# A change to a kernel

A Trainium2 kernel in raw Bass for eight cores. Each change is traced through the code before it is run; then its result is given, and at the end why.

## The inputs

The reference program's inputs, by name, type and shape, before any split over the cores:

~~~text
x: float32 [8, 256, 128]
ctx_1024: float32 [8, 512, 128]
mask_BxS2_bk1: bool [8, 512]
L0_xattn_Wq: float32 [128, 128]
L0_xattn_bq: float32 [128]
L0_xattn_Wk: float32 [128, 128]
L0_xattn_bk: float32 [128]
L0_xattn_Wv: float32 [128, 128]
L0_xattn_bv: float32 [128]
L0_xattn_Wo: float32 [128, 128]
L0_xattn_bo: float32 [128]
L0_xattn_w1: float32 [64, 3]
L0_xattn_b1: float32 [64]
L0_xattn_w2: float32 [64, 64]
L0_xattn_b2: float32 [64]
L0_xattn_w3: float32 [1, 64]
L0_xattn_b3: float32 [1]
L0_ffn_rms_w: float32 [128]
L0_ffn_gate_w: float32 [8, 128]
L0_ffn_W1: float32 [8, 128, 512]
L0_ffn_b1: float32 [8, 512]
L0_ffn_W2: float32 [8, 512, 128]
L0_ffn_b2: float32 [8, 128]
L1_xattn_Wq: float32 [128, 512]
L1_xattn_Wkv: float32 [128, 1024]
L1_xattn_Wo: float32 [512, 128]
L1_xattn_ln_x_g: float32 [128]
L1_xattn_ln_x_b: float32 [128]
L1_xattn_ln_l_g: float32 [128]
L1_xattn_ln_l_b: float32 [128]
L1_xattn_ln_o_g: float32 [128]
L1_xattn_ln_o_b: float32 [128]
L1_ffn_router_w: float32 [128, 8]
L1_ffn_expert_bias: float32 [8]
L1_ffn_w1: float32 [8, 128, 128]
L1_ffn_w2: float32 [8, 128, 128]
L1_ffn_w3: float32 [8, 128, 128]
L1_ffn_sw1: float32 [128, 128]
L1_ffn_sw2: float32 [128, 128]
L1_ffn_sw3: float32 [128, 128]
~~~

## The kernel

This version passes the check below. Parts that the changes do not touch are left out, as marked.

~~~python
from contextlib import ExitStack
import numpy as np
import concourse.bass as bass
from concourse import mybir
F32 = mybir.dt.float32
F32R = mybir.dt.float32r
BF16 = mybir.dt.bfloat16
U8 = mybir.dt.uint8
I32 = mybir.dt.int32
ACT = mybir.ActivationFunctionType
ALU = mybir.AluOpType
AX = mybir.AxisListType
CORES = 8
P = 128
SQ, SK, D = 256, 512, 128
QT, KT = SQ // P, SK // P
H0, DK = 16, 8
SIDE = 4
QUADS = H0 // SIDE
WIDE = P // SIDE
KLOW, QLOW = (0, 0, 1), (0, 1, 0)
ROWS = len(KLOW) * DK
GROUPS = 2
GH = H0 // GROUPS
GQ = GH // SIDE
NROW = SIDE * GQ * QT
LAG = GH + 3
ALONE = H0 - LAG - 1
NE1ST, NE2 = 3, 10
H1, DH = 8, 64
INNER = H1 * DH
IC = INNER // P
NK1 = SK + SQ
KJ = NK1 // P
HALFK = NK1 // 2
E0, F0 = 8, 512
FC = F0 // P
E1 = 8
NE1 = E1 + 1
TH = 64
JOINED = {
    "first": (("X", QT * D), ("ident", P)),
    "keys": (("ctxT", SK), ("wkT", QUADS * P), ("bk", QUADS), ("bklow", QUADS), ("klow", 1)),
    "queries": (("wqT", QUADS * P), ("bq", QUADS), ("bqlow", QUADS), ("qlow", 1)),
    "values": (("CN", KT * D), ("wvT", D), ("bv", 1), ("gx", 1), ("bx", 1)),
    "consts": (("boB", D), ("woT", D), ("sel", SIDE), ("w1c", 3 * TH), ("w2T", TH), ("w3c", P), ("b1c", 1), ("b2c", 1), ("b3c", 1)),
    "late": (("rmsw", 1), ("gwT", E0), ("rank", E0), ("b1t", E0 * FC), ("b2t", D), ("gl", D), ("bl", D), ("gout", D), ("bout", D), ("rw", E1), ("biasB", E1)),
}
LN_EPS, RMS_EPS = 1e-5, 1e-6
C0 = 1.0 / DK ** 0.5
K_STEP, Q_STEP = {1: 0, 2: 3, 3: 6}, {1: 1, 2: 4, 3: 7}
K_BANK, Q_BANK = (0, 4, 7, 6), (3, 5, 4, 7)
CT_STEP, V_STEP = 2, 5
K1_BANK = (0, 1, 4, 5)
LOG_T_MIN, LOG_T_MAX = -2.302585092994046, 2.302585092994046
MASKED = 1e30
WARM = (11, 4, 4, 2, 4, 2, 2, 11, 7, 6, 0, 5, 2, 2, 2, 4)
E = 2.718281828459045
PASSES = ((0, 0), (1, 0), (0, 1))
class Steps:
    def __init__(self, eng, sem):
        self.eng, self.sem, self.n = eng, sem, 0
    def mark(self, ins):
        self.n += 1
        ins.then_inc(self.sem, 1)
    def wait(self, later=0):
        self.eng.wait_ge(self.sem, self.n - later)
    def done(self, ins):
        self.mark(ins)
        self.wait()
def product(nc, out, lhsT, rhs, before_low=None):
    for n, (i, j) in enumerate(PASSES):
        if j and before_low:
            before_low()
        mm = nc.tensor.matmul(out, lhsT(i), rhs(j), start=(n == 0), stop=(n == len(PASSES) - 1))
    return mm
def keep_busy(nc, t, n, bank):
    for _ in range(n):
        nc.tensor.matmul(t["ps"][:, bank, :], t["zeros"][:, 0:P], t["zeros"][:, :], start=True, stop=True)
def column(h):
    return (h // GH) * GH + (h % SIDE) * GQ + (h % GH) // SIDE
def values0_bank(k):
    return 7 if k == QUADS - 1 else 6
def s2_banks(g):
    return (4, 5) if g < ALONE else ((2, 3), (0, 1), (4, 5))[(g - ALONE) % 3]
def build(nc, dram, out):
    es = ExitStack()
    with es:
        t = tensors(nc, es)
        s = semaphores(nc, es)
        t["ps"] = es.enter_context(nc.psum_tensor("ps", [P, 8, 512], F32))
        with nc.Block() as block:
            @block.sync
            def _(sp):
                load_first(sp, nc, t, s, dram)
                load_weights(sp, nc, t, s, dram)
                move_pairs(sp, t, s)
                store(sp, nc, t, s, out)
            @block.gpsimd
            def _(pool):
                gpsimd_program(pool, nc, t, s, dram)
            @block.tensor
            def _(pe):
                attention0_tensor(pe, nc, t, s)
                experts0_tensor(pe, nc, t, s)
                attention1_tensor(pe, nc, t, s)
                experts1_tensor(pe, nc, t, s)
            @block.scalar
            def _(act):
                attention0_scalar(act, nc, t, s, dram)
                experts0_scalar(act, nc, t, s)
                attention1_scalar(act, nc, t, s)
                experts1_scalar(act, nc, t, s)
            @block.vector
            def _(dve):
                st = Steps(dve, s["dve_steps"])
                attention0_vector(dve, st, nc, t, s)
                experts0_vector(dve, st, nc, t, s)
                attention1_vector(dve, st, nc, t, s)
                experts1_vector(dve, st, nc, t, s)
def tensors(nc, es):
    t = {}
    def sb(name, shape, dt=F32):
        a = es.enter_context(nc.sbuf_tensor(name, shape, dt))
        t[name] = a
    def two(name, shape, dt=F32, n=2):
        t[name] = [es.enter_context(nc.sbuf_tensor(f"{name}{i}", shape, dt)) for i in range(n)]
    for name, parts in JOINED.items():
        sb(name, [P, sum(n for _, n in parts)])
        at = 0
# ... lines 131 to 151 left out
    sb("eps", [P, 2])
    sb("zeros", [P, 512], BF16)
    sb("front", [P, NK1 + 2 * SQ])
    t["GT"] = t["front"][0:E0, NK1 + SQ:NK1 + 2 * SQ]
# ... lines 156 to 161 left out
    sb("K1", [P, QUADS, SK], F32R)
    sb("V0", [P, KT, H0, WIDE])
    sb("prodsel", [P, H0])
    sb("e1all", [P, 4 * QT * SK])
# ... lines 166 to 168 left out
    after = 2 * FC * SQ
# ... lines 170 to 174 left out
    t["wkvraw"], t["wqraw"] = t["e2all"][:, 0:2 * INNER], t["e2all"][:, 2 * INNER:3 * INNER]
    two("minv", [P, SIDE, GQ, QT], n=GROUPS)
    two("bst", [P, GH * QT, 6], n=GROUPS)
    two("maxT", [NROW, P], F32R, n=GROUPS)
# ... lines 179 to 203 left out
    two("gwp", [P, E0], F32R)
    for n in ("L", "ex", "base", "key", "k1", "k2", "G"):
        sb(n, [P, QT, E0])
    for n in ("mx", "den", "kmx"):
# ... lines 208 to 238 left out
    t["upp"] = [[w[:, i * NE1 * D:(i + 1) * NE1 * D] for w in up] for i in range(2)]
    return t
def semaphores(nc, es):
    names = """
# ... lines 243 to 246 left out
    c_stats c_scales cn_ready ct_mm ct_out lv_ready
    s1_mm s1_min e1_ready e1_used max_mm max_out max_rows0 max_rows1 f_ready features m1_mm g1 m2_mm g2 m3_mm
    logt_ready invt_ready t_ready s2_mm e2_ready pv_mm ot0_out ot0_mm on_ready on_mm on_out wo0_mm x1_ready
    v1_mm v1_out k1_mm k1_high k1_low masked_ready wqkv_split
    x1_stats x1_root x1_scale xn1_ready xt1_mm xt1_high xt1_low gw_split l0_mm shifted0 exps0 gates0 gt_mm gt_out bias_mm
# ... lines 252 to 258 left out
    return {n: es.enter_context(nc.semaphore(n)) for n in names}
def load_first(sp, nc, t, s, dram):
    sp.dma_start(t["first"][:, :], dram["first"]).then_inc(s["first_loaded"], 16)
    sp.dma_start(t["values"][:, :], dram["values"]).then_inc(s["values_loaded"], 16)
    sp.dma_start(t["consts"][:, :], dram["consts"]).then_inc(s["consts_loaded"], 16)
    sp.dma_start(t["wqkvraw"], dram["wqkv"]).then_inc(s["wqkv_loaded"], 16)
def load_weights(sp, nc, t, s, dram):
# ... lines 266 to 271 left out
    for i in range(GROUPS):
        sp.wait_ge(s["max_out"], i + 1)
        row = t["Q1"][ROWS:ROWS + 1, i * GQ:(i + 1) * GQ, :].bitcast(F32)
        rows = bass.AP(row.tensor, row.offset, [[WIDE * row.ap[0][0], SIDE], [1, GQ * SQ]])
        sp.dma_start(rows, t["maxT"][i][:, :].bitcast(F32)).then_inc((s["max_rows0"], s["max_rows1"])[i], 16)
    sp.wait_ge(s["w1_split"], E0)
# ... lines 278 to 282 left out
def move(sp, dst, src, done):
    sp.dma_start(dst.bitcast(F32), src.bitcast(F32)).then_inc(done, 16)
def move_keys(sp, t, pairs, keys, low, done):
    a, b = slice(0, DH), slice(DH, P)
    move(sp, t["Kc"][1][b, pairs, keys], t["Kc"][0][b, pairs, keys], done)
    move(sp, t["Kc"][1][a, pairs, keys], low[b, :, :], done)
def move_keys_back(sp, t, pairs, keys, low, done):
    move(sp, t["Kc"][0][DH:P, pairs, keys], low[0:DH, :, :], done)
def move_pairs(sp, t, s):
# ... lines 292 to 297 left out
    for pairs, jobs, done in ((slice(1, 2), 2, s["pair1_moved"]), (slice(2, IC), 4, s["pairs_moved"])):
        sp.wait_ge(s["job_dve"], jobs)
        other = slice(pairs.start - 1, pairs.stop - 1)
        move_keys(sp, t, pairs, keys, t["Klow"][:, other, :], done)
        for half in (slice(0, DH), slice(DH, P)):
            move(sp, t["QB"][half, other, :], t["Qc"][0][DH:P, pairs, :], done)
        sp.wait_ge(done, 4 * 16)
        move_keys_back(sp, t, pairs, keys, t["Klow"][:, other, :], done)
        sp.wait_ge(s["qlow_ready"], 1)
        move(sp, t["Qc"][0][DH:P, pairs, :], t["Qc"][0][0:DH, pairs, :], done)
def store(sp, nc, t, s, out):
    sp.wait_ge(s["z_added"], NE1)
    sp.dma_start(out.rearrange("(t p) d -> p t d", p=P), t["X"][:, :, :]).then_inc(s["stored"], 16)
    sp.wait_ge(s["stored"], 16)
def root_scale(pool, st, nc, t, var, r1, out, eps, done):
    st.done(nc.gpsimd.tensor_scalar(r1, var, eps, None, ALU.add))
    nc.gpsimd.tensor_tensor(out, r1, t["mhalf"][:, 0:r1.shape[1]], ALU.pow).then_inc(done, 1)
    pool.wait_ge(done, 1)
def router_exps(pool, nc, t, shifted, done):
    pool.wait_ge(shifted, 1)
    nc.gpsimd.tensor_tensor(t["ex"][:, :, :], t["base"][:, :, :], t["ex"][:, :, :], ALU.pow).then_inc(done, 1)
    pool.wait_ge(done, 1)
def split_weights(pool, st, nc, raw, high, low):
    st.done(nc.gpsimd.tensor_copy(high, raw))
    return nc.gpsimd.tensor_tensor(low, raw, high.bitcast(F32), ALU.subtract)
def gpsimd_program(pool, nc, t, s, dram):
    st = Steps(pool, s["pool_steps"])
# ... lines 325 to 327 left out
    pool.wait_ge(s["eps_set"], 1)
    st.done(nc.gpsimd.memset(t["base"][:, :, :], E))
    st.done(nc.gpsimd.memset(t["V0"][:, :, :, DK:WIDE], 0.0))
    nc.gpsimd.memset(t["V0"][:, :, :, DK:DK + 1], 1.0).then_inc(s["v0_set"], 1)
    pool.wait_ge(s["v0_set"], 1)
    pool.wait_ge(s["c_stats"], 1)
    root_scale(pool, st, nc, t, t["cmv"][:, :, 1], t["cr1"][:, :], t["crstd"][:, :], LN_EPS, s["c_scales"])
    def low_parts(k):
        pool.wait_ge(s["k_whole"], k)
        nc.gpsimd.tensor_tensor(t["K1"][:, k, :], t["Kf"], t["Kh"][:, k, :].bitcast(F32), ALU.subtract).then_inc(s["k_ready"], 1)
        pool.wait_ge(s["k_ready"], k + 1)
        pool.wait_ge(s["q_whole"], k)
        nc.gpsimd.tensor_tensor(t["Q1"][:, k, :], t["Qf"], t["Qh"][:, k, :].bitcast(F32), ALU.subtract).then_inc(s["q_ready"], 1)
        pool.wait_ge(s["q_ready"], k + 1)
# ... lines 342 to 374 left out
    pool.wait_ge(s["qlow_zeroed"], 2)
def token_stats(dve, st, nc, src, stats, mv, tiles, done, last_ready=None):
    for i in range(tiles):
        if last_ready and i == tiles - 1:
            dve.wait_ge(*last_ready)
        st.mark(nc.vector.bn_stats(stats[:, i, :], src[:, i, :]))
    for i in range(tiles):
        st.wait(later=tiles - 1 - i)
        ins = nc.vector.bn_aggr(mv[:, i, :], stats[:, i, :])
    ins.then_inc(done, 1)
def normed(dve, nc, t, out, src, mv, rstd, tiles, scales, done):
    dve.wait_ge(scales, 1)
    for i in range(tiles):
        ins = nc.vector.tensor_scalar(out[:, i, :], src[:, i, :], mv[:, i, 0:1], rstd[:, i:i + 1], ALU.subtract, ALU.mult)
    ins.then_inc(done, 1)
def attention0_tensor(pe, nc, t, s):
    ps = t["ps"]
    def keys(k):
        if k == 0:
            pe.wait_ge(s["keys_loaded"], 16)
        if k == 3:
            pe.wait_ge(s["ct_out"], 1)
        nc.tensor.matmul(ps[:, K_BANK[k], :], t["wkT"][:, k * P:(k + 1) * P], t["ctxT"], start=True, stop=True).then_inc(s["k_mm"], 1)
    def queries(k):
        if k == 0:
            pe.wait_ge(s["queries_loaded"], 16)
            pe.wait_ge(s["xt_ready"], 1)
        if k >= 2:
            pe.wait_ge(s["k_whole"], k - 1)
        nc.tensor.matmul(ps[:, Q_BANK[k], 0:SQ], t["wqT"][:, k * P:(k + 1) * P], t["XnT"][:, :], start=True, stop=True).then_inc(s["q_mm"], 1)
    def values0():
        pe.wait_ge(s["values_loaded"], 16)
        pe.wait_ge(s["q_whole"], 1)
        for j in range(KT):
            mm = nc.tensor.matmul(ps[:, 5, j * P:(j + 1) * P], t["ctxT"][:, j * P:(j + 1) * P], t["wvT"], start=True, stop=True)
        mm.then_inc(s["v_mm"], 1)
    def context_transpose():
        pe.wait_ge(s["cn_ready"], 1)
        for j in range(KT):
            mm = nc.tensor.transpose(ps[:, 6, j * P:(j + 1) * P], t["CN"][:, j, :], t["ident"])
        mm.then_inc(s["ct_mm"], 1)
    def score1(h):
        base, quad = WIDE * (h % SIDE), h // SIDE
        if h % SIDE == 0:
            pe.wait_ge(s["k_ready"], quad + 1)
            pe.wait_ge(s["q_ready"], quad + 1)
        if h >= 2:
            pe.wait_ge(s["e1_ready"], h - 1)
        for q in range(QT):
            mm = nc.tensor.matmul(ps[:, 2 * (h % 2) + q, :], t["Q1"][base:base + ROWS, quad, q * P:(q + 1) * P],
                                  t["K1"][base:base + ROWS, quad, :], start=True, stop=True)
        mm.then_inc(s["s1_mm"], 1)
    def maxima_transpose(i):
        pe.wait_ge(s["s1_min"], (i + 1) * GH)
        pe.wait_ge(s["q_whole"], QUADS - 1)
        nc.tensor.transpose(ps[0:NROW, 7, 0:P], t["minv"][i][:, :, :, :].rearrange("p a b c -> p (a b c)"),
                            t["ident"][:, :]).then_inc(s["max_mm"], 1)
    def temperature1(i):
        pe.wait_ge(s["features"], 1)
        pe.wait_ge(s["max_out"], i + 1)
        o = ps[0:TH, 7, P:P + GH]
        fmin = t["minv"][i][:, :, :, :].rearrange("p a b q -> p (a b) q")
        fvar = t["fvar"][i][:, :].rearrange("p (u q) -> p u q", q=QT)
        nc.tensor.matmul(o, t["w1c"][:, 0, :], t["prodsel"][:, i * GH:(i + 1) * GH], start=True, stop=False)
        for q in range(QT):
            nc.tensor.matmul(o, t["w1c"][:, 1, :], fmin[:, :, q], start=False, stop=False)
        pe.wait_ge(s["f_ready"], i + 1)
        for q in range(QT):
            mm = nc.tensor.matmul(o, t["w1c"][:, 2, :], fvar[:, :, q], start=False, stop=(q == QT - 1))
        mm.then_inc(s["m1_mm"], 1)
    def temperature2(i):
        pe.wait_ge(s["g1"], i + 1)
        nc.tensor.matmul(ps[0:TH, 7, P + 32:P + 32 + GH], t["w2T"][:, :], t["h1"][:, :], start=True, stop=True).then_inc(s["m2_mm"], 1)
    def temperature3(i):
        pe.wait_ge(s["g2"], i + 1)
        nc.tensor.matmul(ps[:, 7, P + 64:P + 64 + GH], t["w3c"][:, :], t["h2"][:, :], start=True, stop=True).then_inc(s["m3_mm"], 1)
    def score2_free(g):
        b = s2_banks(g)[0]
        if g % GH == 0:
            pe.wait_ge((s["max_rows0"], s["max_rows1"])[g // GH], 16)
        before = [x for x in range(g) if s2_banks(x)[0] == b]
        if before:
            pe.wait_ge(s["e2_ready"], before[-1] + 1)
        else:
            pe.wait_ge(s["e1_ready"], H0 if b < 4 else 1)
            pe.wait_ge(s["v_out"], 1)
    def score2_tile(g, j):
        base, quad, b = WIDE * (g % SIDE), g // SIDE, s2_banks(g)[0]
        return nc.tensor.matmul(ps[:, b + j // 2, (j % 2) * SQ:(j % 2 + 1) * SQ],
                                t["K1"][base:base + ROWS + 1, quad, j * P:(j + 1) * P],
                                t["Q1"][base:base + ROWS + 1, quad, :], start=True, stop=True)
    def score2(g):
        score2_free(g)
        for j in range(KT):
            mm = score2_tile(g, j)
        mm.then_inc(s["s2_mm"], 1)
    def score2_pair(g):
        score2_free(g)
        score2_free(g + 1)
        for j in range(KT):
            for x in (g, g + 1):
                mm = score2_tile(x, j)
                if j == KT - 1:
                    mm.then_inc(s["s2_mm"], 1)
    def values(k, tiles=range(KT)):
        if tiles[0] == 0:
            pe.wait_ge(s["e2_ready"], SIDE * (k + 1))
            if k == 0:
                pe.wait_ge(s["v_out"], 1)
                pe.wait_ge(s["k_whole"], QUADS - 1)
            elif k < QUADS - 1:
                pe.wait_ge(s["ot0_out"], k)
            else:
                pe.wait_ge(s["v1_out"], NV1)
        for j in tiles:
            for g in range(SIDE):
                h = SIDE * k + g
                mm = nc.tensor.matmul(ps[g * WIDE:(g + 1) * WIDE, values0_bank(k), 0:SQ], t["V0"][:, j, h, :], t["e2"][h % NE2][:, j, :],
                                      start=(j == 0), stop=(j == KT - 1))
        if tiles[-1] == KT - 1:
            mm.then_inc(s["pv_mm"], 1)
    def output_transposes(k):
        if k == 0:
            pe.wait_ge(s["e2_ready"], max(g for g in range(H0) if s2_banks(g)[0] == 2) + 1)
        pe.wait_ge(s["ot0_out"], k + 1)
        for q in range(QT):
            mm = nc.tensor.transpose(ps[:, 2 + q, k * P:(k + 1) * P], t["OT0"][:, k, q * P:(q + 1) * P], t["ident"][:, :])
        if k == QUADS - 1:
            mm.then_inc(s["ot0_mm"], 1)
    def values1(j):
        if j == 0:
            pe.wait_ge(s["logt_ready"], GROUPS)
        else:
            pe.wait_ge(s["v1_out"], j)
        context_values1(pe, nc, t, s, j)
    def keys1(m):
        pe.wait_ge(s["e2_ready"], H0)
        pe.wait_ge(s["wqkv_split"], 3)
        product(nc, ps[:, K1_BANK[m], :], lambda p: t["wkvp"][p][:, m * P:(m + 1) * P], lambda p: t["LTp"][p][:, 0:SK]).then_inc(s["k1_mm"], 1)
    def warm(h):
        if h == CT_STEP + 1:
            pe.wait_ge(s["ct_out"], 1)
        if h == V_STEP + 1:
            pe.wait_ge(s["v_out"], 1)
        if h == V_STEP + 3:
            pe.wait_ge(s["k_whole"], QUADS - 1)
        bank = 7 if h <= CT_STEP else 6 if h <= V_STEP or h > V_STEP + 2 else 5
        keep_busy(nc, t, WARM[h], bank)
    pe.wait_ge(s["zeros_set"], 1)
    keep_busy(nc, t, 16, 1)
    pe.wait_ge(s["first_loaded"], 16)
    keep_busy(nc, t, 6, 1)
    pe.wait_ge(s["xn_ready"], 1)
    for i in range(QT):
        mm = nc.tensor.transpose(ps[:, 2, i * P:(i + 1) * P], t["Xn"][:, i, :], t["ident"])
    mm.then_inc(s["xt_mm"], 1)
    keys(0)
    queries(0)
    keep_busy(nc, t, 4, 1)
    score1(0)
    score1(1)
    for h in range(H0):
        if 1 <= h and h + 1 < H0 and h != GH + 3:
            score1(h + 1)
        for k in range(1, QUADS):
            if h == K_STEP[k]:
                keys(k)
            if h == Q_STEP[k]:
                queries(k)
        if h == CT_STEP:
            context_transpose()
        if h == V_STEP:
            values0()
        if h == GH + 1:
            maxima_transpose(0)
        if h == GH + 2:
            temperature1(0)
            score1(h + 2)
            keep_busy(nc, t, 3, 6)
            temperature2(0)
            keep_busy(nc, t, 2, 6)
            temperature3(0)
        if LAG <= h < H0 - 1:
            if h > LAG:
                keep_busy(nc, t, 7 if h == LAG + 1 else 3, 6)
            score2(h - LAG)
        warm(h)
    g = ALONE
    maxima_transpose(1)
    values(0, range(1))
    temperature1(1)
    score2_pair(g)
    values(0, range(1, 2))
    temperature2(1)
    values(0, range(2, KT))
    temperature3(1)
    score2(g + 2)
    values1(0)
    score2(g + 3)
    pe.wait_ge(s["ot0_out"], 1)
    keep_busy(nc, t, 6, 6)
    for k in range(1, QUADS - 1):
        score2_pair(g + 4 * k)
        if k == 1:
            values1(1)
        else:
            pe.wait_ge(s["ot0_out"], k)
            keep_busy(nc, t, 3, 6)
        values(k, range(1))
        score2_pair(g + 4 * k + 2)
        values(k, range(1, KT))
    for k in range(QUADS - 1):
        output_transposes(k)
    values(QUADS - 1)
    keys1(0)
    output_transposes(QUADS - 1)
    keys1(1)
    pe.wait_ge(s["on_ready"], 1)
    for q in range(QT):
        mm = nc.tensor.transpose(ps[:, 7, q * P:(q + 1) * P], t["On"][:, q, :], t["ident"][:, :])
    mm.then_inc(s["on_mm"], 1)
    for q in range(QT):
        nc.tensor.matmul(ps[:, 2 + q, 0:P], t["bv"].to_broadcast([P, P]), t["woT"][:, :], start=True, stop=False)
    pe.wait_ge(s["on_out"], 1)
    for q in range(QT):
        mm = nc.tensor.matmul(ps[:, 2 + q, 0:P], t["OnT"][:, q * P:(q + 1) * P], t["woT"][:, :], start=False, stop=True)
    mm.then_inc(s["wo0_mm"], 1)
    keys1(2)
    keys1(3)
NV1 = 2
def context_values1(pe, nc, t, s, j):
    if j == 0:
        pe.wait_ge(s["lv_ready"], 1)
        pe.wait_ge(s["wqkv_split"], 1)
    product(nc, t["ps"][:, v1_bank(j), :], lambda p: t["LTp"][p][:, j * P:(j + 1) * P],
            lambda p: t["wkvp"][p][:, INNER:2 * INNER]).then_inc(s["v1_mm"], 1)
def v1_bank(j):
    return 7 if j < NV1 else j
def load_table(nc, t, function, n):
    nc.scalar.activation(t["unused"][:, n:n + 1], t["eps"][:, 0:1], function)
def root(act, nc, t, out, var, stats, done, scale=1.0, eps=0):
    act.wait_ge(stats, 1)
    nc.scalar.activation(out[:, :], var, ACT.Sqrt, scale=scale, bias=t["eps"][:, eps:eps + 1]).then_inc(done, 1)
def inverse_root(dve, nc, out, r, rooted, done):
    dve.wait_ge(rooted, 1)
    nc.vector.reciprocal(out[:, :], r[:, :]).then_inc(done, 1)
def attention0_scalar(act, nc, t, s, dram):
    ps = t["ps"]
    act.dma_start(t["keys"][:, :], dram["keys"]).then_inc(s["keys_loaded"], 16)
    act.dma_start(t["queries"][:, :], dram["queries"]).then_inc(s["queries_loaded"], 16)
    def high_keys(k):
        act.wait_ge(s["k_mm"], k + 1)
        nc.scalar.activation(t["Kh"][:, k, :], ps[:, K_BANK[k], :], ACT.Identity, scale=t["klow"],
                             bias=t["bklow"][:, k:k + 1]).then_inc(s["k_high"], 1)
        if k:
            if k > 1:
                act.wait_ge(s["k_ready"], k)
            nc.scalar.activation(t["Kf"], ps[:, K_BANK[k], :], ACT.Identity, bias=t["bk"][:, k:k + 1],
                                 accum_out=t["ksum"][:, k:k + 1]).then_inc(s["k_whole"], 1)
    def high_queries(k):
        act.wait_ge(s["q_mm"], k + 1)
        nc.scalar.activation(t["Qh"][:, k, :], ps[:, Q_BANK[k], 0:SQ], ACT.Identity, scale=t["qlow"],
                             bias=t["bqlow"][:, k:k + 1]).then_inc(s["q_high"], 1)
        if k:
            if k > 1:
                act.wait_ge(s["q_ready"], k)
            nc.scalar.activation(t["Qf"], ps[:, Q_BANK[k], 0:SQ], ACT.Identity, bias=t["bq"][:, k:k + 1],
                                 accum_out=t["qsum"][:, k:k + 1]).then_inc(s["q_whole"], 1)
# ... lines 643 to 652 left out
    def exps1(h):
        act.wait_ge(s["s1_min"], h + 1)
        if h >= NE1ST:
            act.wait_ge(s["e1_used"], h - NE1ST + 1)
        for q in range(QT):
            a = nc.scalar.activation(t["e1"][h % NE1ST][:, q, :], ps[:, 2 * (h % 2) + q, :], ACT.Exp, scale=-1.0,
                                     bias=t["minv"][h // GH][:, h % SIDE, h % GH // SIDE, q:q + 1])
        a.then_inc(s["e1_ready"], 1)
    def exps2(g):
        act.wait_ge(s["s2_mm"], g + 1)
        if g % GH == 0:
            act.wait_ge(s["t_ready"], g // GH + 1)
        if g == 0:
            act.wait_ge(s["wqkv_split"], 3)
        if g == H0 - LAG:
            act.wait_ge(s["e1_used"], H0)
        if g == NE2 - 1:
            act.wait_ge(s["w1_split"], E0)
        if g >= NE2:
            act.wait_ge(s["pv_mm"], (g - NE2) // SIDE + 1)
        b, c = s2_banks(g)[0], column(g)
        nc.scalar.activation(t["e2"][g % NE2][:, :, :].rearrange("p j q -> p (j q)"),
                             ps[:, b:b + 2, :].rearrange("p a b -> p (a b)"), ACT.Exp,
                             scale=t["tscale"][:, c:c + 1]).then_inc(s["e2_ready"], 1)
    def maxima_rows(i):
        act.wait_ge(s["max_mm"], i + 1)
        nc.scalar.copy(t["maxT"][i][:, :], ps[0:NROW, 7, 0:P]).then_inc(s["max_out"], 1)
    def temperature(i):
        act.wait_ge(s["m1_mm"], i + 1)
        nc.scalar.activation(t["h1"][:, :], ps[0:TH, 7, P:P + GH], ACT.Gelu, bias=t["b1c"][:, :]).then_inc(s["g1"], 1)
        act.wait_ge(s["m2_mm"], i + 1)
        nc.scalar.activation(t["h2"][:, :], ps[0:TH, 7, P + 32:P + 32 + GH], ACT.Gelu, bias=t["b2c"][:, :]).then_inc(s["g2"], 1)
    def inverse(i):
        act.wait_ge(s["logt_ready"], i + 1)
        nc.scalar.activation(t["invt"][:, :], t["logt"][:, :], ACT.Exp, scale=-1.0).then_inc(s["invt_ready"], 1)
    def high_keys1(m):
        act.wait_ge(s["k1_mm"], m + 1)
        nc.scalar.copy(t["Kc"][0][:, m, 0:SK], ps[:, K1_BANK[m], :]).then_inc(s["k1_high"], 1)
    for h in range(H0):
        exps1(h)
        for k in range(1, QUADS):
            if h == K_STEP[k]:
                high_keys(k)
            if h == Q_STEP[k]:
                high_queries(k)
        if h == V_STEP:
            act.wait_ge(s["v0_set"], 1)
            act.wait_ge(s["v_mm"], 1)
            nc.scalar.copy(t["V0"][:, :, :, 0:DK], ps[:, 5, :].rearrange("p (j h d) -> p j h d", j=KT, h=H0)).then_inc(s["v_out"], 1)
        if h == CT_STEP:
            act.wait_ge(s["values_loaded"], 16)
            act.wait_ge(s["ct_mm"], 1)
# ... lines 705 to 707 left out
        if h == GH + 2:
            temperature(0)
        if h == LAG:
            inverse(0)
        if h > LAG:
            exps2(h - LAG - 1)
        if h == H0 - 1:
            maxima_rows(1)
    load_table(nc, t, ACT.Gelu, 2)
    temperature(1)
    load_table(nc, t, ACT.Exp, 3)
    for g in range(H0 - LAG - 1, H0):
        exps2(g)
        if g == H0 - LAG:
            inverse(1)
    load_table(nc, t, ACT.Sqrt, 4)
# ... lines 724 to 731 left out
def attention0_vector(dve, st, nc, t, s):
    ps = t["ps"]
    def keys0():
        dve.wait_ge(s["k_high"], 1)
        nc.vector.scalar_tensor_tensor(t["K1"][:, 0, :], ps[:, K_BANK[0], :], t["bk"][:, 0:1], t["Kh"][:, 0, :].bitcast(F32),
                                       ALU.add, ALU.subtract, t["ksum"][:, 0:1]).then_inc(s["k_ready"], 1)
    def queries0():
        dve.wait_ge(s["q_high"], 1)
        nc.vector.scalar_tensor_tensor(t["Q1"][:, 0, :], ps[:, Q_BANK[0], 0:SQ], t["bq"][:, 0:1], t["Qh"][:, 0, :].bitcast(F32),
                                       ALU.add, ALU.subtract, t["qsum"][:, 0:1]).then_inc(s["q_ready"], 1)
    nc.vector.memset(t["zeros"][:, :], 0.0).then_inc(s["zeros_set"], 1)
    dve.wait_ge(s["first_loaded"], 16)
    token_stats(dve, st, nc, t["X"], t["stats"], t["mv"], QT, s["x_stats"])
# ... lines 745 to 747 left out
    dve.wait_ge(s["queries_loaded"], 16)
    nc.vector.tensor_scalar(t["bqs"], t["bqs"], -C0, None, ALU.mult).then_inc(s["bq_ready"], 1)
    dve.wait_ge(s["values_loaded"], 16)
    token_stats(dve, st, nc, t["CN"], t["cstats"], t["cmv"], KT, s["c_stats"])
# ... lines 752 to 756 left out
    def constants():
        dve.wait_ge(s["consts_loaded"], 16)
        dve.wait_ge(s["xn_ready"], 1)
        st.mark(nc.vector.tensor_tensor(t["X"][:, :, :], t["X"][:, :, :],
                                        t["boB"].rearrange("p (a d) -> p a d", a=1).to_broadcast([P, QT, D]), ALU.add))
        for f, c in enumerate((-1.0 / (SQ * SK), -1.0 / SQ, 1.0 / (SQ * (SK - 1.0) * (SK / 2) ** 2))):
            st.mark(nc.vector.tensor_scalar(t["w1c"][:, f, :], t["w1c"][:, f, :], c, None, ALU.mult))
    def features():
        dve.wait_ge(s["k_ready"], QUADS)
        dve.wait_ge(s["q_ready"], QUADS)
        st.done(nc.vector.tensor_tensor(t["ksum"][:, :], t["ksum"][:, :], t["qsum"][:, :], ALU.mult))
        for i in range(GROUPS):
            ins = nc.vector.tensor_tensor(
                t["prodsel"][:, i * GH:(i + 1) * GH].rearrange("p (g k) -> p g k", g=SIDE),
                t["sel"].rearrange("p (g a) -> p g a", a=1).to_broadcast([P, SIDE, GQ]),
                t["ksum"][:, i * GQ:(i + 1) * GQ].rearrange("p (a k) -> p a k", a=1).to_broadcast([P, SIDE, GQ]), ALU.mult)
        ins.then_inc(s["features"], 1)
    def row_min(h):
        dve.wait_ge(s["s1_mm"], h + 1)
        nc.vector.tensor_reduce(t["minv"][h // GH][:, h % SIDE, h % GH // SIDE, :], ps[:, 2 * (h % 2):2 * (h % 2) + QT, :], AX.X,
                                ALU.min).then_inc(s["s1_min"], 1)
# ... lines 778 to 792 left out
    def temperature_log(i):
        dve.wait_ge(s["m3_mm"], i + 1)
        st.done(nc.vector.tensor_scalar(t["logt"][:, :], ps[:, 7, P + 64:P + 64 + GH], t["b3c"][:, :], LOG_T_MIN, ALU.add, ALU.max))
        nc.vector.tensor_scalar(t["logt"][:, :], t["logt"][:, :], LOG_T_MAX, None, ALU.min).then_inc(s["logt_ready"], 1)
    def temperature_scale(i):
        dve.wait_ge(s["invt_ready"], i + 1)
        nc.vector.tensor_scalar(t["tscale"][:, i * GH:(i + 1) * GH], t["invt"][:, :], -0.5 / C0, None,
                                ALU.mult).then_inc(s["t_ready"], 1)
# ... lines 801 to 819 left out
    def output_copy(k):
        dve.wait_ge(s["pv_mm"], k + 1)
        nc.vector.tensor_copy(t["OT0"][:, k, :], ps[:, values0_bank(k), 0:SQ]).then_inc(s["ot0_out"], 1)
    def values1_out(j):
        dve.wait_ge(s["v1_mm"], j + 1)
        nc.vector.tensor_copy(t["V1"][:, j, :, :], ps[:, v1_bank(j), :].rearrange("p (h d) -> p h d", h=H1)).then_inc(s["v1_out"], 1)
# ... lines 826 to 843 left out
    ps = t["ps"]
# ... lines 845 to 847 left out
        mm = nc.tensor.transpose(ps[:, 7, i * P:(i + 1) * P], t["Xn"][:, i, :], t["ident"][:, :])
# ... lines 849 to 852 left out
    def low():
        pe.wait_ge(s["xt1_low"], 1)
    def up(e):
        pe.wait_ge(s["w1_split"], e + 1)
        if e >= 2:
            pe.wait_ge(s["h_out"], (e - 1) * FC)
        for f in range(FC):
            mm = product(nc, ps[:, 2 * (e % 2) + f // 2, (f % 2) * SQ:(f % 2 + 1) * SQ], lambda p: t["W1p"][p][:, e, f * P:(f + 1) * P],
                         lambda p: t["XnTp"][p][:, :], low if e == 0 and f == 0 else None)
            if f % 2:
                mm.then_inc(s["h_mm"], 1)
    def down(e):
        pe.wait_ge(s["down0a_loaded"] if e < E0 // 2 else s["down0b_loaded"], 16)
        pe.wait_ge(s["h_out"], (e + 1) * FC)
        if e == 0:
            pe.wait_ge(s["k1_low"], IC)
        if e >= 2:
            pe.wait_ge(s["y_added"], e - 1)
        for i in range(QT):
            for f in range(FC):
                mm = nc.tensor.matmul(ps[:, 4 + e % 2, i * P:(i + 1) * P], t["hT"][(e % 2) * FC + f][:, i * P:(i + 1) * P],
                                      t["W2"][:, e, f, :], start=(f == 0), stop=(f == FC - 1))
        mm.then_inc(s["y_mm"], 1)
# ... lines 876 to 878 left out
        mm = product(nc, ps[:, 6, i * E0:(i + 1) * E0], lambda p: t["XnTp"][p][:, i * P:(i + 1) * P], lambda p: t["gwp"][p][:, :])
# ... lines 880 to 895 left out
    ps = t["ps"]
# ... lines 897 to 909 left out
def over_experts(a):
    return a[:, :].rearrange("p (t a) -> p t a", a=1).to_broadcast([P, QT, E0])
def over_tiles(a):
    return a[:, :].rearrange("p (a e) -> p a e", a=1).to_broadcast([P, QT, E0])
def first_of_max(st, nc, t, dst, src):
    st.done(nc.vector.tensor_reduce(t["mx"][:, :], src[:, :, :], AX.X, ALU.max))
    st.done(nc.vector.tensor_tensor(t["key"][:, :, :], src[:, :, :], over_experts(t["mx"]), ALU.is_equal))
    st.done(nc.vector.tensor_tensor(t["key"][:, :, :], t["key"][:, :, :], over_tiles(t["rank"]), ALU.mult))
    st.done(nc.vector.tensor_reduce(t["kmx"][:, :], t["key"][:, :, :], AX.X, ALU.max))
    st.done(nc.vector.tensor_tensor(dst[:, :, :], t["key"][:, :, :], over_experts(t["kmx"]), ALU.is_equal))
def router_weights(dve, st, nc, w, wp, done):
    st.done(nc.vector.tensor_copy(wp[0][:, :], w[:, :]))
    nc.vector.tensor_tensor(wp[1][:, :], w[:, :], wp[0][:, :].bitcast(F32), ALU.subtract).then_inc(done, 1)
def experts0_vector(dve, st, nc, t, s):
    ps = t["ps"]
    dve.wait_ge(s["x1_ready"], 1)
    token_stats(dve, st, nc, t["X"], t["stats"], t["mv"], QT, s["x1_stats"])
    def low_keys1(m):
        dve.wait_ge(s["k1_high"], m + 1)
        low = t["Klowc"][:, m - 1, :] if m else t["Kc"][1][:, 0, 0:SK]
        nc.vector.tensor_tensor(low, ps[:, K1_BANK[m], :], t["Kc"][0][:, m, 0:SK].bitcast(F32), ALU.subtract).then_inc(s["k1_low"], 1)
# ... lines 931 to 974 left out
def own_half(r):
    return slice(r * DH, (r + 1) * DH)
def other_half(r):
    return own_half(1 - r)
JOBS = (("Q", 0, 4), ("K", 0, 1), ("Q", 2, 6), ("K", 2, 7), ("V", 0, 6))
EARLY = 3
VALUES_UNIT = 1
UNITS = H1 * QT
def values1_bank(c):
    return 0 if c == IC - 1 else 6
def project_bank(c):
    return 1 if c == IC - 1 else 6
def job_view(t, n):
    kind, m, bank = JOBS[n]
    src = t["ps"][:, bank, :].rearrange("p (c q) -> p c q", c=2)
    if kind == "Q":
        return (src, *(t["Qc"][p][:, m:m + 2, :] for p in range(2)))
    return (src, t["Kc"][0][:, m:m + 2, SK:NK1], t["Klow"][:, m - 1:m + 1, :] if m else None)
def attention1_tensor(pe, nc, t, s):
    ps = t["ps"]
# ... lines 995 to 1000 left out
        mm = nc.tensor.transpose(ps[:, 7, i * P:(i + 1) * P], t["Xn"][:, i, :], t["ident"][:, :])
# ... lines 1002 to 1005 left out
    def low():
        pe.wait_ge(s["lat_low"], 1)
    def job(n):
        kind, m, bank = JOBS[n]
        if kind == "V":
            pe.wait_ge(s["job_act"], n)
            pe.wait_ge(s["job_dve"], n)
        for a in range(2):
            half = ps[:, bank, a * SQ:(a + 1) * SQ]
            if kind == "Q":
                mm = product(nc, half, lambda p: t["wqp"][p][:, (m + a) * P:(m + a + 1) * P], lambda p: t["LTp"][p][:, SK:NK1],
                             low if n == 0 and a == 0 else None)
            elif kind == "K":
                mm = product(nc, half, lambda p: t["wkvp"][p][:, (m + a) * P:(m + a + 1) * P], lambda p: t["LTp"][p][:, SK:NK1])
            else:
                mm = product(nc, ps[:, bank + a, :], lambda p: t["LTp"][p][:, SK + a * P:SK + (a + 1) * P],
                             lambda p: t["wkvp"][p][:, INNER:2 * INNER])
        mm.then_inc(s["job_mm"], 1)
    def low_keys():
        pe.wait_ge(s["job_dve"], 2)
# ... lines 1026 to 1052 left out
    def transposes(u):
        pe.wait_ge(s["e_ready"], u + 1)
        if u:
            pe.wait_ge(s["et_dve"], u)
            pe.wait_ge(s["et_act"], u)
        else:
            pe.wait_ge(s["qlow_ready"], 1)
        for j in range(KJ):
            mm = nc.tensor.transpose(ps[:, 4 + j // 3, (j % 3) * P:(j % 3 + 1) * P], t["eA"][u % 2][:, j // 3, (j % 3) * P:(j % 3 + 1) * P],
                                     t["ident"][:, :])
            if j % 3 == 2:
                mm.then_inc(s["et_mm"], 1)
    def values(c, part):
        if part == 0:
            pe.wait_ge(s["et_dve"], 4 * (c + 1))
            pe.wait_ge(s["et_act"], 4 * (c + 1))
            if c == 0:
                pe.wait_ge(s["job_act"], len(JOBS))
                pe.wait_ge(s["job_dve"], len(JOBS))
            if c == IC - 1:
                pe.wait_ge(s["s_min"], UNITS)
            elif c:
                pe.wait_ge(s["y_added1"], c)
        n = KJ * 2 // 3
        for i in range(part * n, (part + 1) * n):
            j, r = i // 2, i % 2
            mm = nc.tensor.matmul(ps[r * DH:(r + 1) * DH, values1_bank(c), 0:SQ], t["V1"][:, j, 2 * c + r, :], t["eT"][c % 2][:, j, r, :],
                                  start=(j == 0), stop=(j == KJ - 1))
        if part == 2:
            mm.then_inc(s["pv1_mm"], 1)
    def project(c):
        if c == 0:
            pe.wait_ge(s["wod_loaded"], 16)
        pe.wait_ge(s["ot_out"], c + 1)
        for r in range(2):
            for q in range(QT):
                mm = nc.tensor.matmul(ps[:, project_bank(c) + r, (QT + q) * P:(QT + q + 1) * P], t["OT"][c % 2][r * DH:(r + 1) * DH, q * P:(q + 1) * P],
                                      t["wo"][r * DH:(r + 1) * DH, c, :], start=True, stop=True)
            mm.then_inc(s["wo1_mm"], 1)
    for n in range(EARLY):
# ... lines 1093 to 1096 left out
    for u in range(UNITS):
# ... lines 1098 to 1102 left out
        if u == VALUES_UNIT:
            job(EARLY + 1)
        if u >= 4 and u % 4 and u < UNITS - 1:
            values(u // 4 - 1, u % 4 - 1)
        if u >= 8 and u % 4 == 0:
            project(u // 4 - 2)
    project(IC - 2)
# ... lines 1110 to 1112 left out
def attention1_scalar(act, nc, t, s):
    ps = t["ps"]
# ... lines 1115 to 1123 left out
    def job(n):
        kind, m, bank = JOBS[n]
        act.wait_ge(s["job_mm"], n + 1)
        if kind == "V":
            ins = nc.scalar.copy(t["V1"][:, KT, :, :], ps[:, bank, :].rearrange("p (h d) -> p h d", h=H1))
        else:
            src, high, _ = job_view(t, n)
            ins = nc.scalar.activation(high, src, ACT.Copy, scale=-1.0 / DH if kind == "Q" else 1.0)
        ins.then_inc(s["job_act"], 1)
    def exps(u):
        act.wait_ge(s["s_min"], u + 1)
        e = t["eA"][u % 2]
        nc.scalar.activation(e, e, ACT.Exp, scale=-1.0, bias=t["mn"][:, u % 2:u % 2 + 1],
                             accum_out=t["den1"][:, u:u + 1]).then_inc(s["e_ready"], 1)
    def output_copy(c):
        act.wait_ge(s["pv1_mm"], c + 1)
        if c >= 2:
            act.wait_ge(s["wo1_mm"], 2 * (c - 1))
        nc.scalar.copy(t["OT"][c % 2], ps[:, values1_bank(c), 0:SQ]).then_inc(s["ot_out"], 1)
# ... lines 1143 to 1148 left out
    for u in range(UNITS):
        c, r, q = u // 4, u // QT % 2, u % QT
        if u >= 8 and u % 4 == 0:
            output_copy(c - 2)
        if u == UNITS - 1:
# ... lines 1154 to 1165 left out
def attention1_vector(dve, st, nc, t, s):
    ps = t["ps"]
# ... lines 1168 to 1180 left out
    def job(n):
        kind, m, bank = JOBS[n]
        if kind == "V":
            dve.wait_ge(s["job_mm"], n + 1)
            ins = nc.vector.tensor_copy(t["V1"][:, KT + 1, :, :], ps[:, bank + 1, :].rearrange("p (h d) -> p h d", h=H1))
        else:
            dve.wait_ge(s["job_act"], n + 1)
            src, high, low = job_view(t, n)
            if kind == "Q" and m == 0:
                ins = nc.vector.scalar_tensor_tensor(low[:, 0, :], src[:, 0, :], -1.0 / DH, high[:, 0, :].bitcast(F32), ALU.mult, ALU.subtract)
            elif kind == "Q":
                ins = low_queries(src, high, slice(0, 2), slice(m - 1, m + 1))
            elif m:
                ins = nc.vector.tensor_tensor(low, src, high.bitcast(F32), ALU.subtract)
            else:
                for c, low in ((0, t["Kc"][1][:, 0, SK:NK1]), (1, t["Klow"][:, 0, :])):
                    ins = nc.vector.tensor_tensor(low, src[:, c, :], high[:, c, :].bitcast(F32), ALU.subtract)
        ins.then_inc(s["job_dve"], 1)
    def low_queries(src, high, pairs, places):
        for r in range(2):
            half = own_half(r)
            ins = nc.vector.scalar_tensor_tensor(t["Qlow"][r][half, places, :], src[half, pairs, :], -1.0 / DH,
                                                 high[half, pairs, :].bitcast(F32), ALU.mult, ALU.subtract)
        return ins
    def second_pair():
        src, high, _ = job_view(t, 0)
        low_queries(src, high, slice(1, 2), slice(0, 1)).then_inc(s["qlow_ready"], 1)
    def row_min(u):
        dve.wait_ge(s["s_mm"], u + 1)
        if u >= 2:
            dve.wait_ge(s["et_mm"], 2 * (u - 1))
        nc.vector.tensor_tensor_reduce(t["eA"][u % 2], ps[:, 2 * (u % 2):2 * (u % 2) + 2, 0:HALFK], t["masked"], 1.0, 3e38, ALU.add,
                                       ALU.min, t["mn"][:, u % 2:u % 2 + 1]).then_inc(s["s_min"], 1)
    def inverse_sums(c):
        dve.wait_ge(s["e_ready"], 4 * (c + 1))
        st.done(nc.vector.reciprocal(t["rz1"][:, 4 * c:4 * c + 4], t["den1"][:, 4 * c:4 * c + 4]))
    def add_heads(c):
        for r in range(2):
            dve.wait_ge(s["wo1_mm"], 2 * c + r + 1)
            for q in range(QT):
                u = 4 * c + r * QT + q
                part, scale = ps[:, project_bank(c) + r, (QT + q) * P:(QT + q + 1) * P], t["rz1"][:, u:u + 1]
                if u < QT:
                    ins = nc.vector.tensor_scalar(t["y"][:, q, :], part, scale, None, ALU.mult)
                else:
                    if r == 0 and q:
                        dve.wait_ge(s["y_added1"], c)
                    else:
                        st.wait(later=r)
                    ins = nc.vector.scalar_tensor_tensor(t["y"][:, q, :], part, scale, t["y"][:, q, :], ALU.mult, ALU.add)
                if r and q:
                    ins.then_inc(s["y_added1"], 1)
                else:
                    st.mark(ins)
    dve.wait_ge(s["masked_ready"], 1)
    dve.wait_ge(s["kc_moved"], 3 * 16)
    for n in range(EARLY - 1):
        job(n)
    second_pair()
    row_min(0)
    job(EARLY - 1)
    row_min(1)
    job(EARLY)
    for u in range(UNITS):
        c, r, q = u // 4, u // QT % 2, u % QT
        dve.wait_ge(s["et_mm"], 2 * u + 1)
        if c >= 2:
            dve.wait_ge(s["pv1_mm"], c - 1)
        nc.vector.tensor_copy(t["eT"][c % 2][:, 0:3, r, q * P:(q + 1) * P], ps[:, 4, 0:3 * P].rearrange("p (j q) -> p j q", q=P)).then_inc(s["et_dve"], 1)
        if u + 2 < UNITS:
            row_min(u + 2)
        if u == VALUES_UNIT:
            job(EARLY + 1)
        if u >= 8 and u % 4 == 0:
            inverse_sums(c - 2)
            add_heads(c - 2)
        if u == UNITS - 2:
            st.done(nc.vector.tensor_tensor(t["X"][:, :, :], t["X"][:, :, :],
                                            t["bout"][:, :].rearrange("p (a d) -> p a d", a=1).to_broadcast([P, QT, D]), ALU.add))
            inverse_sums(IC - 2)
    inverse_sums(IC - 1)
    for c in range(IC - 2, IC):
        add_heads(c)
    st.wait()
    token_stats(dve, st, nc, t["y"], t["ystats"], t["ymv"], QT, s["y_stats"], last_ready=(s["y_added1"], IC))
    dve.wait_ge(s["y_stats"], 1)
# ... lines 1267 to 1276 left out
PLACE = [E1, *range(E1)]
NHID, NSILU = 4, 3
DOWN1_BANKS = (4, 5, 7, 6)
def down1_bank(e):
    return DOWN1_BANKS[e % len(DOWN1_BANKS)]
def up1(t, i, p, e):
    return t["upp"][i][p][:, PLACE[e] * D:(PLACE[e] + 1) * D]
def experts1_tensor(pe, nc, t, s):
    ps = t["ps"]
    keep_busy(nc, t, 26, 3)
    pe.wait_ge(s["xn3_ready"], 1)
    for i in range(QT):
        mm = nc.tensor.transpose(ps[:, 7, i * P:(i + 1) * P], t["Xn"][:, i, :], t["ident"][:, :])
    mm.then_inc(s["xt3_mm"], 1)
    keep_busy(nc, t, 3, 3)
    pe.wait_ge(s["up1_split"], 2)
    pe.wait_ge(s["wod_loaded"], 16)
    pe.wait_ge(s["rw_split"], 1)
    pe.wait_ge(s["xt3_high"], 1)
    def router():
        pe.wait_ge(s["xt3_low"], 1)
        for i in range(QT):
            mm = product(nc, ps[:, 6, i * E1:(i + 1) * E1], lambda p: t["XnTp"][p][:, i * P:(i + 1) * P], lambda p: t["rwp"][p][:, :])
        mm.then_inc(s["l1_mm"], 1)
    def up(e):
        if e >= NHID:
            pe.wait_ge(s["hid_ready"], e - NHID + 1)
        for i in range(2):
            mm = product(nc, ps[:, e % NHID, i * SQ:(i + 1) * SQ], lambda p: up1(t, i, p, e), lambda p: t["XnTp"][p][:, :],
                         before_low=router if e + i == 0 else None)
        mm.then_inc(s["u_mm"], 1)
    def down(e):
        pe.wait_ge(s["hid_ready"], e + 1)
        if e == DOWN1_BANKS.index(6):
            pe.wait_ge(s["shifted1"], 1)
        if e >= len(DOWN1_BANKS):
            pe.wait_ge(s["z_added"], e - len(DOWN1_BANKS) + 1)
        for i in range(QT):
            mm = nc.tensor.matmul(ps[:, down1_bank(e), i * P:(i + 1) * P], t["hid"][e % NHID][:, i * P:(i + 1) * P], t["wd"][:, PLACE[e], :],
                                  start=True, stop=True)
        mm.then_inc(s["z_mm"], 1)
    for e in range(NHID - 1):
# ... lines 1319 to 1324 left out
    ps = t["ps"]
# ... lines 1326 to 1337 left out
def experts1_vector(dve, st, nc, t, s):
    ps = t["ps"]
# ... lines 1340 to 1346 left out
    def hidden(e):
        dve.wait_ge(s["silu"], e + 1)
        if e >= NHID:
            dve.wait_ge(s["z_mm"], e - NHID + 1)
        nc.vector.tensor_tensor(t["hid"][e % NHID], t["hid"][NHID + e % NSILU], ps[:, e % NHID, SQ:2 * SQ], ALU.mult).then_inc(s["hid_ready"], 1)
    def add(e):
# ... lines 1353 to 1355 left out
        else:
            for i in range(QT):
                if e == 1 or i == QT - 1:
                    dve.wait_ge(s["z_added"], e)
                else:
# ... lines 1361 to 1386 left out
def kernel(**inputs):
# ... lines 1388 to 1390 left out
    w = lambda a: np.ascontiguousarray(a)
    def stacked(a, low=None):
        a = a.reshape(QUADS, SIDE, DK, -1)
        rooms = np.zeros((QUADS, SIDE, WIDE, a.shape[3]), np.float32)
        for part in range(len(KLOW)):
            if low is None or low[part]:
                rooms[:, :, part * DK:(part + 1) * DK] = a
        return rooms
    def stacked_weights(a):
        return stacked(a).reshape(QUADS * P, D).T
    def stacked_bias(a, low=None, last=0.0):
        rooms = stacked(a, low)
        rooms[:, :, ROWS] = last
        return rooms.reshape(QUADS, P).T
    def low_rows(low):
        rooms = np.zeros((SIDE, WIDE), np.float32)
        rooms[:, 0:ROWS] = np.repeat(low, DK)
        return rooms.reshape(P, 1)
    sel = np.zeros((SIDE, WIDE, SIDE), np.float32)
    for g in range(SIDE):
        sel[g, 0:DK, g] = 1
    col = lambda n: v[n].reshape(D, 1)
    rows = lambda a: np.broadcast_to(a.reshape(1, -1), (P, a.size))
    tiles = lambda a: a.reshape(-1, P, a.shape[1]).transpose(1, 0, 2).reshape(P, -1)
    by_row = lambda a: a.transpose(1, 0, 2).reshape(a.shape[1], -1)
    pieces = {
        "ident": np.eye(P, dtype=np.float32), "sel": sel.reshape(P, SIDE), "klow": low_rows(KLOW), "qlow": low_rows(QLOW),
        "wqT": stacked_weights(v["L0_xattn_Wq"]), "bq": stacked_bias(v["L0_xattn_bq"]), "bqlow": stacked_bias(v["L0_xattn_bq"], QLOW),
        "wkT": stacked_weights(v["L0_xattn_Wk"]), "bk": stacked_bias(v["L0_xattn_bk"], last=-1.0),
# ... lines 1420 to 1430 left out
    def join(name, more):
        parts = []
        for part, n in JOINED[name]:
            a = more[part] if part in more else pieces[part]
            whole = np.zeros((P, n), np.float32)
            whole[0:a.shape[0]] = a
            parts.append(whole)
        return np.concatenate(parts, axis=1)
# ... lines 1439 to 1454 left out
    dram = {n: nc.dram_tensor("in_" + n, a.shape, mybir.dt.from_np(a.dtype), kind="ExternalInput").ap()
            for n, a in cores[0].items()}
    out = nc.dram_tensor("out", [SQ, D], F32, kind="ExternalOutput").ap()
# ... lines 1458 to 1461 left out
~~~

## The check

Each version is built for the chip and then run in the instruction-level simulator with its race detector on. The run must end, and the outputs must be finite and agree with the reference within bounds. A version can fail by a data race, a semaphore race, a deadlock, NaN or inf, wrong values, a read of memory that it has not written, or a refusal by the build. The simulator fills memory that was never written with NaN and refuses most reads of bytes that still belong to an earlier tile.

## Change 1, to the kernel above

~~~diff
--- before.py
+++ after.py
@@ -77,6 +77,9 @@
 def keep_busy(nc, t, n, bank):
     for _ in range(n):
         nc.tensor.matmul(t["ps"][:, bank, :], t["zeros"][:, 0:P], t["zeros"][:, :], start=True, stop=True)
+def beside(nc, t, base, bank):
+    half = P // 2 if base < P // 2 else 0
+    nc.tensor.matmul(t["ps"][:, bank, :], t["zeros"][half:half + P // 2, 0:P], t["zeros"][half:half + P // 2, :], start=True, stop=True)
 def column(h):
     return (h // GH) * GH + (h % SIDE) * GQ + (h % GH) // SIDE
 def values0_bank(k):
@@ -413,7 +416,7 @@
         for j in range(KT):
             mm = nc.tensor.transpose(ps[:, 6, j * P:(j + 1) * P], t["CN"][:, j, :], t["ident"])
         mm.then_inc(s["ct_mm"], 1)
-    def score1(h):
+    def score1(h, spare=None):
         base, quad = WIDE * (h % SIDE), h // SIDE
         if h % SIDE == 0:
             pe.wait_ge(s["k_ready"], quad + 1)
@@ -423,7 +426,10 @@
         for q in range(QT):
             mm = nc.tensor.matmul(ps[:, 2 * (h % 2) + q, :], t["Q1"][base:base + ROWS, quad, q * P:(q + 1) * P],
                                   t["K1"][base:base + ROWS, quad, :], start=True, stop=True)
-        mm.then_inc(s["s1_mm"], 1)
+            if q == QT - 1:
+                mm.then_inc(s["s1_mm"], 1)
+            if spare is not None:
+                beside(nc, t, base, spare)
     def maxima_transpose(i):
         pe.wait_ge(s["s1_min"], (i + 1) * GH)
         pe.wait_ge(s["q_whole"], QUADS - 1)
@@ -463,11 +469,14 @@
         return nc.tensor.matmul(ps[:, b + j // 2, (j % 2) * SQ:(j % 2 + 1) * SQ],
                                 t["K1"][base:base + ROWS + 1, quad, j * P:(j + 1) * P],
                                 t["Q1"][base:base + ROWS + 1, quad, :], start=True, stop=True)
-    def score2(g):
+    def score2(g, spare=None):
         score2_free(g)
         for j in range(KT):
             mm = score2_tile(g, j)
-        mm.then_inc(s["s2_mm"], 1)
+            if j == KT - 1:
+                mm.then_inc(s["s2_mm"], 1)
+            if spare is not None and j % 2:
+                beside(nc, t, WIDE * (g % SIDE), spare)
     def score2_pair(g):
         score2_free(g)
         score2_free(g + 1)
@@ -511,6 +520,8 @@
         pe.wait_ge(s["e2_ready"], H0)
         pe.wait_ge(s["wqkv_split"], 3)
         product(nc, ps[:, K1_BANK[m], :], lambda p: t["wkvp"][p][:, m * P:(m + 1) * P], lambda p: t["LTp"][p][:, 0:SK]).then_inc(s["k1_mm"], 1)
+    def spare_bank(h):
+        return 7 if h <= CT_STEP else 6 if h <= V_STEP or h > V_STEP + 2 else 5
     def warm(h):
         if h == CT_STEP + 1:
             pe.wait_ge(s["ct_out"], 1)
@@ -518,8 +529,7 @@
             pe.wait_ge(s["v_out"], 1)
         if h == V_STEP + 3:
             pe.wait_ge(s["k_whole"], QUADS - 1)
-        bank = 7 if h <= CT_STEP else 6 if h <= V_STEP or h > V_STEP + 2 else 5
-        keep_busy(nc, t, WARM[h], bank)
+        keep_busy(nc, t, WARM[h], spare_bank(h))
     pe.wait_ge(s["zeros_set"], 1)
     keep_busy(nc, t, 16, 1)
     pe.wait_ge(s["first_loaded"], 16)
@@ -535,7 +545,7 @@
     score1(1)
     for h in range(H0):
         if 1 <= h and h + 1 < H0 and h != GH + 3:
-            score1(h + 1)
+            score1(h + 1, spare_bank(h - 1))
         for k in range(1, QUADS):
             if h == K_STEP[k]:
                 keys(k)
@@ -549,7 +559,7 @@
             maxima_transpose(0)
         if h == GH + 2:
             temperature1(0)
-            score1(h + 2)
+            score1(h + 2, 6)
             keep_busy(nc, t, 3, 6)
             temperature2(0)
             keep_busy(nc, t, 2, 6)
@@ -557,7 +567,7 @@
         if LAG <= h < H0 - 1:
             if h > LAG:
                 keep_busy(nc, t, 7 if h == LAG + 1 else 3, 6)
-            score2(h - LAG)
+            score2(h - LAG, 6)
         warm(h)
     g = ALONE
     maxima_transpose(1)
@@ -568,11 +578,13 @@
     temperature2(1)
     values(0, range(2, KT))
     temperature3(1)
+    keep_busy(nc, t, 3, 6)
     score2(g + 2)
     values1(0)
+    keep_busy(nc, t, 4, 6)
     score2(g + 3)
     pe.wait_ge(s["ot0_out"], 1)
-    keep_busy(nc, t, 6, 6)
+    keep_busy(nc, t, 3, 6)
     for k in range(1, QUADS - 1):
         score2_pair(g + 4 * k)
         if k == 1:
@@ -1238,8 +1250,8 @@
         job(n)
     second_pair()
     row_min(0)
+    row_min(1)
     job(EARLY - 1)
-    row_min(1)
     job(EARLY)
     for u in range(UNITS):
         c, r, q = u // 4, u // QT % 2, u % QT
~~~

### Trace

1. The diff, in its order.
 - `beside` is new: a matmul of 64 rows of `zeros`, from partition 64 or 0, into all 512 columns of a given bank.
 - `score1` gets `spare`; `s1_mm` stays on the q = 1 matmul, and a `beside` may follow each q.
 - `score2` gets `spare`; `s2_mm` stays on j = 3, with a `beside` after j = 1 and j = 3.
 - `spare_bank(h)` holds the bank choice formerly inside `warm`.
 - Loop calls pass `spare_bank(h - 1)` to `score1`, or 6 to `score1(h + 2)` and `score2`.
 - After the loop, `keep_busy(nc, t, 3, 6)` goes in before `score2(g + 2)` and `keep_busy(nc, t, 4, 6)` before `score2(g + 3)`; the one after the `ot0_out` wait falls from 6 to 3.
 - In `attention1_vector`, `row_min(1)` moves ahead of `job(EARLY - 1)`.

2. Operands of `beside`. `zeros` is `[P, 512]` BF16, set whole by the vector memset that increments `zeros_set`, and the tensor program waits for `zeros_set` before any matmul. Base 0 or 32 gives `half` = 64; base 64 or 96 gives 0. Both slices have 64 rows, 128 stationary columns and 512 moving columns; the output is 512 fp32 columns, exactly one bank. The score itself uses 24 or 25 rows in the other half of the array. Score banks are 0 to 5, and need checking against the spare bank.

3. Does a `beside` share a bank with the score next to it? `score1` writes `2 * (h % 2) + q`, so banks 0 to 3. Its spares are 5, 6 or 7. `score2(0)` to `score2(3)` use banks (4, 5) because `g < ALONE`, with ALONE = 16 - 11 - 1 = 4, and their spare is 6. They are disjoint.

4. Does the early spare bank hold live data? At h = 1 to 3, `score1(2)` to `score1(4)` use bank 7. `keys(2)` writes bank 7 at h = 3, but after `score1(4)` in program order, and the Trainium skill's TensorE page says MATMULs start and complete in program order. Nothing earlier put a live result in bank 7.
 At h = 4, the spare is `spare_bank(3)` = 6. Bank 6 took the context transposes at h = 2, and `warm(3)` waited `ct_out >= 1` before this point. At h = 5 and 6 it is again 6, and `keys(3)` writes bank 6 only after `score1(7, 6)`.

5. Middle trips. At h = 7 and 8 the spare is `spare_bank(6)` and `spare_bank(7)`, both 5. The last live contents of bank 5 are the values of h = 5, and `warm(6)` waits `v_out >= 1`, incremented by the scalar copy out of bank 5. At h = 9 the spare is `spare_bank(8)` = 6, holding `keys(3)`. `warm(8)` waits `k_whole >= 3`; `k_whole` goes up for k = 1, 2, 3, and the third comes from the last printed read of `K_BANK[3]` = 6. Using `h - 1` rather than `h` matters here: it places each spare after the matching wait in `warm`.

6. Last trips. At h = 10, `score1(11, 6)` and `score1(12, 6)` follow that same wait. At h = 11 to 14 `score2(0..3, 6)` also write bank 6, and `score1(13..15)` get `spare_bank(11..13)` = 6. `queries(3)` is in 7 and `maxima_transpose(0)` in 7. The first live write of bank 6 after h = 8 is `values(0, range(1))`, behind the loop in program order. So no spare inside the loop touches a live result.

7. Does moving `mm.then_inc` inside the loop alter a count? For `score1` it fires once, at q = 1; for `score2` once, at j = 3. `s1_mm` still rises by 1 per head and `s2_mm` by 1 per g. The following `beside` carries no increment and touches nothing that the consumer reads.

8. After the loop, bank 6 belongs to the attention output of the first quad: `values0_bank(0)` returns 6, since 0 is not QUADS - 1 = 3. `values(0, range(1))` opens with `start=(j == 0)`, `values(0, range(1, 2))` adds, and `values(0, range(2, KT))` ends with `mm.then_inc(s["pv_mm"], 1)`. Then `temperature3(1)`, then the new `keep_busy(nc, t, 3, 6)`. It writes zeros with `start=True` over all 128 partitions and 512 columns of bank 6.

9. Who reads bank 6 then? `output_copy(0)` on the vector engine: `dve.wait_ge(s["pv_mm"], k + 1)`, then `tensor_copy(t["OT0"][:, k, :], ps[:, values0_bank(k), 0:SQ])`, incrementing `ot0_out`. It cannot begin before `pv_mm` is 1. Does anything make the three new matmuls come after it? Between the two on the tensor queue stands one wait, `pe.wait_ge(s["g2"], i + 1)` with i = 1.

10. Can `g2 >= 2` imply `ot0_out >= 1`? The second `g2` comes from `temperature(1)`'s second Gelu, which needs `m2_mm >= 2`. `temperature2(1)` is issued before `values(0, range(2, KT))`, so that chain can complete before `pv_mm` reaches 1. It carries no edge from the copy. `keep_busy` itself waits for nothing.

11. The old order was `score2(g + 2)`, `values1(0)`, `score2(g + 3)`, `pe.wait_ge(s["ot0_out"], 1)`, and only then `keep_busy(nc, t, 6, 6)`. That wait is still printed, but it now stands behind 3 + 4 = 7 full-bank writes. The second batch sits after `score2(6)` and `values1(0)`. `score2_free(6)` has b = 4 and waits `e2_ready >= 4`; `values1(0)` waits `logt_ready`, `lv_ready`, `wqkv_split`. `logt_ready >= 2` depends on `m3_mm` from `temperature3(1)`, and the printed part shows no order of `output_copy(0)` before that log. Even if it held, it would protect only the second batch. The first three still have nothing that orders them after the copy.

12. Size of the clash: PE writes bank 6, all four quadrants, columns 0 to 511; the vector engine reads bank 6, all partitions, columns 0 to 255. The Trainium skill's PSUM page calls simultaneous access by two engines to one bank and quadrant a collision. With no overlap in time, zeros can still replace the quad's sums before the copy. Both follow from the one missing order.

13. The vector move: `row_min(1)` waits `s_mm >= 2` and reads banks 2 and 3; `job(2)` is a "Q" job on bank 6 that increments `job_dve`. If the tensor program needs `job_dve >= 3` before score 1, this would be a cycle. The score function and lines 1093 to 1096 and 1098 to 1102 are left out, so no claim is made. It lies in attention 1, after the bank 6 clash.

14. Weighing: the in-loop spares are closed by `warm`'s waits and program order. The post-loop `keep_busy(nc, t, 3, 6)` overwrites a finished result with nothing that orders it after that result's copy, on every schedule. The race detector should meet it before wrong values reach the output, and before the attention 1 reorder matters. The forecast is a data race in PSUM bank 6.

Verdict before the run: it fails with a data race (chance of passing: 3 in 100).

### Result

The version failed with a data race.

~~~text
PsumBankConflict: PSUM bank conflict (core 0): PE WRITE(ps) and the earlier PE WRITE(ps) both use PSUM bank 7, partitions 0-31, and nothing orders them: the earlier instruction is PE instruction #59 and engine PE is only synchronized with PE instructions through #51. PSUM collision: two Tensor Engine matmuls from different row tiles (stationary operands at SBUF partitions 0 and 64, tiling mode 64x128) write the same PSUM bank quadrant (partitions 0-127 and 0-127) without ordering. The PE array runs different row tiles of one tiling mode concurrently; on trn2 this is NRT error 1004 (PSUM_COLLISION) at 4 or more fp32 columns per matmul and silently wrong sums at 1-2 columns.
Prior Instruction I-283 :  PE Matmult out=[dt.float32@ps_set+3584:[[4096, 128], [1, 512]]] in=[dt.bfloat16@zeros_set:[[512, 64], [1, 512]], dt.bfloat16@zeros_set:[[512, 64], [1, 128]]] start_tensor_calc=True stop_tensor_calc=True tile_size=(64, 128) tile_position=(0, 0) 
Current Instruction I-297 :  PE Matmult out=[dt.float32@ps_set+3584:[[4096, 128], [1, 512]]] in=[dt.bfloat16@zeros_set+32768:[[512, 64], [1, 512]], dt.bfloat16@zeros_set+32768:[[512, 64], [1, 128]]] start_tensor_calc=True stop_tensor_calc=True tile_size=(64, 128) tile_position=(64, 0) 
  F
~~~

## Trying a fix

The message names two `beside` writes of bank 7. Counting tensor matmuls from 1, #59 is the one after q = 1 of `score1(3)` (base 96, row tile 0); I-297 follows q = 0 of `score1(4)` (base 0, row tile 64). The latter's waits reach only #51, `queries(1)`. `beside` sets this off: its row half changes while all 128 output partitions stay. Banks 5 and 6 meet the same switch. Giving each half its own output partitions separates the quadrants without a wait. Step 8's bank 6 overwrite is a second fault. Each post-loop batch needs a bank already released: the next score's own first bank, after `score2_free`. Waiting for `ot0_out` there might deadlock if the vector program copies later than `values1_out(0)`.

~~~diff
--- before.py
+++ after.py
@@ -80,5 +80,6 @@
 def beside(nc, t, base, bank):
     half = P // 2 if base < P // 2 else 0
-    nc.tensor.matmul(t["ps"][:, bank, :], t["zeros"][half:half + P // 2, 0:P], t["zeros"][half:half + P // 2, :], start=True, stop=True)
+    rows = slice(half, half + P // 2)
+    nc.tensor.matmul(t["ps"][rows, bank, :], t["zeros"][rows, 0:P // 2], t["zeros"][rows, :], start=True, stop=True)
 def column(h):
     return (h // GH) * GH + (h % SIDE) * GQ + (h % GH) // SIDE
@@ -579,8 +580,10 @@
     values(0, range(2, KT))
     temperature3(1)
-    keep_busy(nc, t, 3, 6)
+    score2_free(g + 2)
+    keep_busy(nc, t, 3, s2_banks(g + 2)[0])
     score2(g + 2)
     values1(0)
-    keep_busy(nc, t, 4, 6)
+    score2_free(g + 3)
+    keep_busy(nc, t, 4, s2_banks(g + 3)[0])
     score2(g + 3)
     pe.wait_ge(s["ot0_out"], 1)
~~~

Row tile 0 now writes partitions 0-63 and row tile 64 writes 64-127, so no quadrant is shared. Banks 4 and 2 are filled only after `e2_ready` reaches 4 and 5, and the scores then overwrite them. The repeated waits add no count. What remains open is whether the 64 by 64 tile is accepted beside other tiling modes, and whether the moved `row_min(1)` closes a cycle in the left-out part of attention 1. Passing is likelier than not. Chance of passing: 76 in 100.

The patched version passed the check.

The run confirms the patch as a whole, not on a chip, and not the bank 6 hunks alone. It cures the collision, but gives up half of the columns in each `beside`; the two post-loop batches now wait in `score2_free`. "Banks 5 and 6 meet the same switch" is wrong for bank 5: the `beside` writes in `score1(8)` and `score1(9)` all take row tile 64. The deadlock remark guessed at left-out vector lines.

## Why change 1 failed

The deciding rule is in the message and the Trainium skill's PSUM page: different row tiles of one tiling mode may not write one bank and quadrant without synchronization. The skill's in-order start and completion of matmuls does not keep row tiles from overlapping. Before the change the filler used all 128 rows, so it had no row halves to collide.

On a chip the rule's violation gives a collision when the writes overlap. Here four transposes and four full-row `keep_busy` matmuls lie between the pair. Whether they separate the two is not shown here, so harm from this pair is unclear (not run).

The trace in hindsight. The forecast was right, but by a wrong cause: the trace blamed bank 6, tensor against vector, where the message names two tensor writes of bank 7.

Step 14 decided it. Its "in-loop spares are closed by `warm`'s waits and program order" is false, since neither orders the two writes that the message names. Its forecast that the detector meets bank 6 first is false too. Step 2 had both halves but never compared them across heads.

The post-loop overwrite of steps 8 to 12 holds by the printed code, though the message does not show it. The patched version lacks it: that filler goes to banks 4 and 2 behind `score2_free`. Step 13 rested on left-out lines and made no claim; the patched version keeps the `row_min(1)` move and passed, so the cycle that the step feared is not there.

To carry over. When filler matmuls that use only part of the rows are added to a tensor stream, list the start partition, tiling mode and bank of each, and check that writes from different row tiles of one tiling mode to one bank and quadrant have a synchronization between them, beyond queue order.
